# Gather-completion semaphores of the general edge-sum path: one shared counter replaced by one per gathered buffer

A Trainium2 kernel in raw Bass, reviewed for correctness before it was run.

## The reference

~~~python
import numpy as np
import jax
import jax.numpy as jnp
def _softmax(x, axis=-1):
    return jax.nn.softmax(x, axis=axis)
def _gelu(x):
    return jax.nn.gelu(x, approximate=True)
def _silu(x):
    return jax.nn.silu(x)
def _sigmoid(x):
    return jax.nn.sigmoid(x)
def _layernorm(x, axis=-1, eps=1e-05):
    m = jnp.mean(x, axis=axis, keepdims=True)
    v = jnp.var(x, axis=axis, keepdims=True)
    return (x - m) / jnp.sqrt(v + eps)
def _scatter_add(tgt, idx, src, axis=0):
    return tgt.at[idx].add(src)
def _segment_sum(src, seg, n):
    return jax.ops.segment_sum(src, seg, n)
kernel_name = 'mk_gnn_resnorm_d1_gnn_r64_a16d61'
def setup_inputs(seed: int=0):
    np.random.seed(seed)
    _w = jnp.asarray
    def _rec_inputs():
        import jax
        import jax.numpy as jnp
        _gk = jax.random.key(seed)
        x = -0.0003713 + 1 * jax.random.normal(jax.random.fold_in(_gk, 1), (50000, 256), jnp.float32)
        _s = jax.random.randint(jax.random.fold_in(_gk, 2), (12500,), 0, 50000, jnp.int32)
        _d = jax.random.randint(jax.random.fold_in(_gk, 3), (12500,), 0, 50000, jnp.int32)
        _loop = jnp.arange(50000, dtype=jnp.int32)
        src = jnp.concatenate([_s, _d, _loop])
        dst = jnp.concatenate([_d, _s, _loop])
        _o = jnp.argsort(dst, stable=True)
        src = src[_o]
        dst = dst[_o]
        return (x, src, dst)
    x, src, dst = _rec_inputs()
    def _L0_gnn_setup():
        import jax, jax.numpy as jnp
        import numpy as np
        N_NODES = 50000
        def _gcn_layer(h_in, W, b, src, dst, norm_edge, n_nodes):
            h = h_in @ W
            msg = h[src] * norm_edge[:, None]
            agg = jax.ops.segment_sum(msg, dst, num_segments=n_nodes)
            return agg + b
        key = jax.random.key(seed)
        ks = jax.random.split(key, 8)
        n, c_in, c_out = (N_NODES, 256, 256)
        hid = 2 * c_out
        E = 12500
        x = jax.random.normal(ks[0], (n, c_in), dtype=jnp.float32)
        edge_index = jax.random.randint(ks[1], (2, E), 0, n, dtype=jnp.int64)
        def glorot(k, fan_in, fan_out):
            s = jnp.sqrt(6.0 / (fan_in + fan_out)).astype(jnp.float32)
            return jax.random.uniform(k, (fan_in, fan_out), jnp.float32, -s, s)
        return {'x': x, 'edge_index': edge_index, 'W1': glorot(ks[2], c_in, hid), 'b1': jnp.zeros((hid,), jnp.float32), 'W2': glorot(ks[3], hid, hid), 'b2': jnp.zeros((hid,), jnp.float32), 'W3': glorot(ks[4], hid, c_out), 'b3': jnp.zeros((c_out,), jnp.float32)}
    _L0_gnn_all = _L0_gnn_setup()
    _L0_gnn_in = {k: v for k, v in _L0_gnn_all.items() if k in ('W1', 'b1', 'W2', 'b2', 'W3', 'b3')}
    del _L0_gnn_all
    return {'x': x, 'src': src, 'dst': dst, 'L0_gnn_W1': _L0_gnn_in['W1'], 'L0_gnn_b1': _L0_gnn_in['b1'], 'L0_gnn_W2': _L0_gnn_in['W2'], 'L0_gnn_b2': _L0_gnn_in['b2'], 'L0_gnn_W3': _L0_gnn_in['W3'], 'L0_gnn_b3': _L0_gnn_in['b3']}
def reference(x, src, dst, L0_gnn_W1, L0_gnn_b1, L0_gnn_W2, L0_gnn_b2, L0_gnn_W3, L0_gnn_b3):
    import jax
    import jax.numpy as jnp
    def _L0_gnn_ref(x, edge_index, W1, b1, W2, b2, W3, b3):
        import jax, jax.numpy as jnp
        import numpy as np
        N_NODES = 50000
        def _gcn_layer(h_in, W, b, src, dst, norm_edge, n_nodes):
            h = h_in @ W
            msg = h[src] * norm_edge[:, None]
            agg = jax.ops.segment_sum(msg, dst, num_segments=n_nodes)
            return agg + b
        n = x.shape[0]
        loops = jnp.arange(n, dtype=edge_index.dtype)
        src = jnp.concatenate([edge_index[0], loops])
        dst = jnp.concatenate([edge_index[1], loops])
        deg = jax.ops.segment_sum(jnp.ones_like(dst, dtype=x.dtype), dst, num_segments=n)
        dinv = jnp.where(deg > 0, jax.lax.rsqrt(deg), 0.0)
        norm_edge = dinv[src] * dinv[dst]
        h = x
        for W, b in ((W1, b1), (W2, b2), (W3, b3)):
            h = jax.nn.relu(_gcn_layer(h, W, b, src, dst, norm_edge, n))
        return h
    edge_index = jnp.stack([src, dst])
    x = _layernorm(x + _L0_gnn_ref(x, edge_index, L0_gnn_W1, L0_gnn_b1, L0_gnn_W2, L0_gnn_b2, L0_gnn_W3, L0_gnn_b3), axis=-1)
    return x
_drawn_inputs = setup_inputs
def setup_inputs(seed=0):
    import zlib
    import numpy as np
    out = dict(_drawn_inputs(seed))
    spreads = {'L0_gnn_b1': (0.0, 0.1), 'L0_gnn_b2': (0.0, 0.1), 'L0_gnn_b3': (0.0, 0.1)}
    factors = {}
    for name, (base, spread) in spreads.items():
        noise = np.random.default_rng([zlib.crc32(name.encode()), seed]).standard_normal(out[name].shape)
        drawn = base * np.exp(spread * noise) if base else spread * noise
        out[name] = jnp.asarray(drawn.astype(out[name].dtype))
    for name, factor in factors.items():
        out[name] = (out[name] * factor).astype(out[name].dtype)
    return out
~~~

## The kernel before

This version passed the check below.

Parts that the change does not touch are left out, as marked.

~~~python
from contextlib import ExitStack
import concourse.bass as bass
from concourse import mybir
ALU = mybir.AluOpType
ACT = mybir.ActivationFunctionType
AX = mybir.AxisListType
F32 = mybir.dt.float32
F32R = mybir.dt.float32r
BF16 = mybir.dt.bfloat16
I32 = mybir.dt.int32
P = 128
TS = 4
BLK = 250
WIN = 2 * BLK
SLOTS = 128
ROUNDS = 14
RELBIT = 16
CHUNK = 125
EPS = 1e-5
FAR = 1000000.0
def gnn_kernel(nc, x, src, dst, W1, b1, W2, b2, W3, b3, out):
    N, C = x.shape
    E = src.shape[0]
    H = W1.shape[1]
    NS = -(-N // (TS * P))
    NT = NS * TS
    NP = NT * P
    NB = E // BLK
    NCH = E // CHUNK
    KC, KH = C // P, H // P
    TAIL = N - (NS - 1) * TS * P
    TF, TR = TAIL // P, TAIL % P
    assert E % BLK == 0 and E % CHUNK == 0 and N < 1 << RELBIT and NS <= P
    assert TR % 16 == 0 and TR and H == 512 and C == 256
    def dram(name, shape, dt=F32):
        return nc.dram_tensor(name, shape, dt, kind="Internal").ap()
# ... lines 37 to 44 left out
    def sb(ctx, name, shape, dt=F32):
        return ctx.enter_context(nc.sbuf_tensor(name, shape, dt))
    def ps(ctx, name, shape, dt=F32):
        return ctx.enter_context(nc.psum_tensor(name, shape, dt))
    def sem(name):
        return top.enter_context(nc.semaphore(name))
    with top:
# ... lines 52 to 69 left out
        def make_slots():
            with ExitStack() as ctx:
# ... lines 72 to 129 left out
                def _(pool):
# ... lines 131 to 133 left out
                    pool.iota(node_id[:], [[P, NT]], base=0, channel_multiplier=1,
                              allow_small_or_imprecise_dtypes=True).then_inc(iotas_ready, 1)
                    pool.memset(win_dst_i[:], 0)
                    pool.memset(win_src_i[:], 0).then_inc(iotas_ready, 1)
                    pool.wait_ge(iotas_ready, 2)
                    pool.wait_ge(blocks_ready, 1)
                    for edges, window, done in ((dst, win_dst_i, dst_windows), (src, win_src_i, src_windows)):
                        blocks = edges.rearrange("(b k) -> b k", k=BLK)
                        for g in range(TS):
                            for h in range(2):
                                pool.indirect_dma_start(
                                    window[0:NS, g, h * BLK:(h + 1) * BLK], None, blocks,
                                    bass.IndirectOffsetOnAxis(ap=block_i[0:NS, h, g:g + 1], axis=0),
                                    bounds_check=NB - 1, oob_is_err=False).then_inc(done, 16)
                @block.scalar
                def _(act):
# ... lines 150 to 158 left out
                def _(pe):
                    pe.wait_ge(first_ready, 1)
                    pe.matmul(ps_first[:], ones_f[0:1, :], first_f[:], start=True, stop=True).then_inc(first_spread, 1)
                    pe.wait_ge(stats_ready, 1)
                    pe.matmul(ps_stats[:], ones_f[:], stats[:], start=True, stop=True).then_inc(stats_summed, 1)
                    pe.wait_ge(keys_ready, 1)
                    for g in range(TS):
# ... lines 166 to 168 left out
                def _(dve):
                    count = [0]
                    def link(ins):
                        count[0] += 1
                        ins.then_inc(prep_chain, 1)
                        dve.wait_ge(prep_chain, count[0])
                    dve.memset(bias_f[:], 0.0).then_inc(zeros_ready, 1)
                    dve.memset(eps_col[:], EPS)
# ... lines 177 to 252 left out
        def make_degrees():
            with ExitStack() as ctx:
# ... lines 255 to 272 left out
                def _(sp):
                    sp.wait_ge(counted_zeroed, 1)
                    general = sp.value_load(general_flag[0:1, 0:1], min_val=0, max_val=1)
                    with sp.If(general == 1):
                        sp.dma_start(counted[0:NS], count_table.rearrange("(s g p) o -> s g (p o)", g=TS, p=P)).then_inc(general_loaded, 16)
                        sp.wait_ge(general_loaded, 16)
                    sp.sem_inc(counts_present, 1)
                    sp.wait_ge(dinv_copied, 2)
                    for k, table in enumerate((dinv_table, weight_table)):
                        sp.dma_start(table.rearrange("(s g p) o -> s g (p o)", g=TS, p=P), turned[0:NS, k]).then_inc(tables_stored, 16)
                    sp.wait_ge(tables_stored, 32)
                @block.vector
                def _(dve):
                    count = [0]
                    def link(ins):
                        count[0] += 1
                        ins.then_inc(degree_chain, 1)
                        dve.wait_ge(degree_chain, count[0])
                    dve.memset(counted[:], 0.0).then_inc(counted_zeroed, 1)
                    dve.memset(ones_b[:], 1.0).then_inc(ones_b_ready, 1)
# ... lines 293 to 324 left out
                def _(pe):
                    pe.wait_ge(ones_b_ready, 1)
                    with pe.Fori(0, NS // 2) as i:
                        for q in range(2):
                            pe.wait_ge(hot_ready, 2 * i + q + 1)
                            for g in range(TS):
                                last = pe.matmul(ps_count[:, bass.ds(2 * TS * i + TS * q + g, 1)], one_hot[:, q, g, :], ones_b[:],
                                                 start=True, stop=True)
                            last.then_inc(tiles_counted, 1)
                    pe.wait_ge(counts_present, 1)
# ... lines 335 to 342 left out
        def loops(body):
            supers = body // TS
            def exists(i, k):
                return not isinstance(i, int) or 0 <= body * i + k < NT
            def follows(i, k, n):
                return not isinstance(i, int) or body * i + k >= n
            def tile_loop(engine, step, ahead=0, behind=0):
                plain, end = 2 if behind else 1, (NT - ahead) // body
                for k in range(-ahead, 0):
                    step(0, k)
                for m in range(plain * body):
                    step(m // body, m % body)
                with engine.Fori(plain, end) as i:
                    for k in range(body):
                        step(i, k)
                for m in range(end * body, NT + behind):
                    step(end, m - end * body)
            def super_loop(engine, step, plain=1):
                end = (NS - 1) // supers
                for n in range(plain * supers):
                    step(n // supers, n % supers)
                with engine.Fori(plain, end) as i:
                    for j in range(supers):
                        step(i, j)
                for n in range(end * supers, NS):
                    step(end, n - end * supers)
            return exists, follows, tile_loop, super_loop
        def super_rows(table, s):
            return table[bass.ds(s * TS * P, TS * P), :].rearrange("(j p) c -> p j c", p=P)
        LAST = (NS - 1) * TS * P
        def load_tail(sp, buffer, table, loaded, tail_loaded):
            sp.dma_start(buffer[0:TR, TF, :], table[LAST + TF * P:N, :]).then_inc(tail_loaded, 16)
            sp.wait_ge(tail_loaded, 16)
            sp.dma_start(buffer[:, 0:TF, :], table[LAST:LAST + TF * P, :].rearrange("(j p) c -> p j c", p=P)).then_inc(loaded, 16)
        edges_loaded, sums_cleared, constants_ready = sem("edges_loaded"), sem("sums_cleared"), sem("constants_ready")
        wide_ready, wide_turned, equal_ready = sem("wide_ready"), sem("wide_turned"), sem("equal_ready")
        repeats_ready, count_ready, write_ready = sem("repeats_ready"), sem("count_ready"), sem("write_ready")
        chunk_gathered, rows_scaled, new_ready = sem("chunk_gathered"), sem("rows_scaled"), sem("new_ready")
        total_ready, chunk_scattered, pool_step = sem("total_ready"), sem("chunk_scattered"), sem("pool_step")
        def general_sums(tag, turn, width, table, weighted, sums, gathers_before):
            with ExitStack() as ctx:
                src_all = sb(ctx, f"src_all_{tag}", [CHUNK, NCH], I32)
                dst_all = sb(ctx, f"dst_all_{tag}", [CHUNK, NCH], I32)
                dst_f = sb(ctx, f"dst_f_{tag}", [CHUNK, NCH])
                zeros = sb(ctx, f"zeros_{tag}", [P, TS, width])
                before = sb(ctx, f"before_{tag}", [CHUNK, CHUNK])
                dst_wide = sb(ctx, f"dst_wide_{tag}", [CHUNK, CHUNK])
                equal = sb(ctx, f"equal_{tag}", [CHUNK, CHUNK])
                repeats = sb(ctx, f"repeats_{tag}", [CHUNK, CHUNK])
                n_before = sb(ctx, f"n_before_{tag}", [CHUNK, 1])
                src_col = sb(ctx, f"src_col_{tag}", [CHUNK, 1], I32)
                dst_col = sb(ctx, f"dst_col_{tag}", [CHUNK, 1], I32)
                write_col = sb(ctx, f"write_col_{tag}", [CHUNK, 2], I32)
                rows = sb(ctx, f"rows_{tag}", [CHUNK, width])
                row_weight = sb(ctx, f"row_weight_{tag}", [CHUNK, 1])
                old = sb(ctx, f"old_{tag}", [CHUNK, width])
                total = sb(ctx, f"total_{tag}", [CHUNK, width])
                ps_dst = ps(ctx, f"ps_dst_{tag}", [CHUNK, CHUNK])
                ps_new = ps(ctx, f"ps_new_{tag}", [CHUNK, width])
                n_gathers = 1 + (table is not None) + weighted
                chunk0 = turn * NCH
                block = ctx.enter_context(nc.Block())
                @block.sync
                def _(sp):
                    general = sp.value_load(general_flag[0:1, 0:1], min_val=0, max_val=1)
                    with sp.If(general == 1):
                        sp.dma_start(src_all[:], src.rearrange("(p c) -> p c", p=CHUNK)).then_inc(edges_loaded, 16)
                        sp.dma_start(dst_all[:], dst.rearrange("(p c) -> p c", p=CHUNK)).then_inc(edges_loaded, 16)
                        sp.wait_ge(constants_ready, 2 * turn + 1)
                        with sp.Fori(0, NS) as s:
                            sp.dma_start(sums[bass.ds(s * TS * P, TS * P), :].rearrange("(p j) c -> p j c", p=P), zeros[:]).then_inc(sums_cleared, 16)
                        sp.wait_ge(sums_cleared, 16 * NS * (turn + 1))
                @block.gpsimd
                def _(pool):
                    general = pool.value_load(general_flag[0:1, 0:1], min_val=0, max_val=1)
                    bounds = {n: pool.to_reg(n - 1) for n in (N, NP)}
                    def gather(buffer, source, n, index):
                        pool.indirect_dma_start(buffer, None, source, bass.IndirectOffsetOnAxis(ap=index, axis=0),
                                                bounds_check=bounds[n], oob_is_err=False).then_inc(chunk_gathered, 16)
                    with pool.If(general == 1):
                        pool.wait_ge(sums_cleared, 16 * NS * (turn + 1))
                        with pool.Fori(0, NCH // 2) as i:
                            for k in range(2):
                                pool.wait_ge(write_ready, chunk0 + 2 * i + k + 1)
                                pool.sem_inc(pool_step, 1)
                                if table is not None:
                                    gather(rows[:], table, N, src_col[:])
                                if weighted:
                                    gather(row_weight[:], dinv_table, NP, src_col[:])
                                gather(old[:], sums, NP, dst_col[:])
                                pool.wait_ge(total_ready, chunk0 + 2 * i + k + 1)
                                pool.sem_inc(pool_step, 1)
                                pool.indirect_dma_start(sums, bass.IndirectOffsetOnAxis(ap=write_col[:, k:k + 1], axis=0), total[:], None,
                                                        bounds_check=bounds[NP], oob_is_err=False).then_inc(chunk_scattered, 16)
                                pool.wait_ge(chunk_scattered, 16 * (chunk0 + 2 * i + k + 1))
                                pool.sem_inc(pool_step, 1)
                @block.vector
                def _(dve):
                    general = dve.value_load(general_flag[0:1, 0:1], min_val=0, max_val=1)
                    with dve.If(general == 1):
                        dve.memset(rows[:], 1.0)
                        dve.tensor_scalar(before[:], iota_free[0:CHUNK, 0:CHUNK], iota_part[0:CHUNK, :], None, ALU.is_lt)
                        dve.memset(zeros[:], 0.0).then_inc(constants_ready, 1)
                        dve.wait_ge(edges_loaded, 32 * (turn + 1))
                        dve.tensor_copy(dst_f[:], dst_all[:]).then_inc(constants_ready, 1)
                        dve.wait_ge(constants_ready, 2 * turn + 2)
                        with dve.Fori(0, NCH // 2) as i:
                            for k in range(2):
                                c = 2 * i + k
                                this_dst = dst_f[:, bass.ds(c, 1)]
                                dve.tensor_copy(dst_wide[:], this_dst.to_broadcast([CHUNK, CHUNK])).then_inc(wide_ready, 1)
                                dve.tensor_copy(src_col[:], src_all[:, bass.ds(c, 1)])
                                dve.tensor_copy(dst_col[:], dst_all[:, bass.ds(c, 1)])
                                dve.wait_ge(wide_turned, chunk0 + c + 1)
                                dve.tensor_scalar(equal[:], ps_dst[:], this_dst, None, ALU.is_equal).then_inc(equal_ready, 1)
                                dve.wait_ge(equal_ready, chunk0 + c + 1)
                                dve.tensor_tensor(repeats[:], equal[:], before[:], ALU.mult).then_inc(repeats_ready, 1)
                                dve.wait_ge(repeats_ready, chunk0 + c + 1)
                                dve.tensor_reduce(n_before[:], repeats[:], AX.X, ALU.add).then_inc(count_ready, 1)
                                dve.wait_ge(count_ready, chunk0 + c + 1)
                                dve.scalar_tensor_tensor(write_col[:, k:k + 1], n_before[:], FAR, this_dst, ALU.mult, ALU.add).then_inc(write_ready, 1)
                                dve.wait_ge(chunk_gathered, 16 * (gathers_before + n_gathers * (c + 1)))
                                if weighted:
                                    dve.tensor_scalar(rows[:], rows[:], row_weight[:], None, ALU.mult).then_inc(rows_scaled, 1)
                                dve.wait_ge(new_ready, chunk0 + c + 1)
                                dve.tensor_tensor(total[:], ps_new[:], old[:], ALU.add).then_inc(total_ready, 1)
                @block.tensor
                def _(pe):
                    general = pe.value_load(general_flag[0:1, 0:1], min_val=0, max_val=1)
                    with pe.If(general == 1):
                        with pe.Fori(0, NCH // 2) as i:
                            for k in range(2):
                                c = 2 * i + k
                                pe.wait_ge(wide_ready, chunk0 + c + 1)
                                pe.transpose(ps_dst[:], dst_wide[:], ident[0:CHUNK, 0:CHUNK]).then_inc(wide_turned, 1)
                                pe.wait_ge(equal_ready, chunk0 + c + 1)
                                if weighted:
                                    pe.wait_ge(rows_scaled, c + 1)
                                else:
                                    pe.wait_ge(chunk_gathered, 16 * (gathers_before + n_gathers * (c + 1)))
                                pe.matmul(ps_new[:], equal[:], rows[:], start=True, stop=True).then_inc(new_ready, 1)
        def layer1():
            body, RS = 16, 16 // TS
            exists, follows, tile_loop, super_loop = loops(body)
            with ExitStack() as ctx:
                x_in = sb(ctx, "x_in", [P, RS, TS, C])
                slot_rows = sb(ctx, "slot_rows", [P, RS, TS, C])
                slot_weight = sb(ctx, "slot_weight", [P, RS, TS])
                index = sb(ctx, "index", [P, RS, TS], I32)
                pick = sb(ctx, "pick", [P, 4, P])
                scaled = sb(ctx, "scaled", [P, 2, C])
                mixed = sb(ctx, "mixed", [P, 2, C])
                turned_hi = sb(ctx, "turned_hi", [P, 2, KC, P], F32R)
                turned_lo = sb(ctx, "turned_lo", [P, 2, KC, P], F32R)
                dinv_super = sb(ctx, "dinv_super", [P, RS, TS])
                h1_out = sb(ctx, "h1_out", [P, RS, TS, H])
                ps_sum = ps(ctx, "ps_sum", [P, 2, 512])
                ps_turn = ps(ctx, "ps_turn", [P, 2, 512])
                ps_h = ps(ctx, "ps_h", [P, 2, H])
                x_loaded = [sem(f"x_loaded_{j}") for j in range(RS)]
                x_tail_loaded = sem("x_tail_loaded")
                rows_gathered = [sem(f"rows_gathered_{k}") for k in range(body)]
                h1_stored = [sem(f"h1_stored_{j}") for j in range(RS)]
                buffer_free = sem("buffer_free")
                index_ready, buffers_zeroed, pick_ready = sem("index_ready"), sem("buffers_zeroed"), sem("pick_ready")
                sum_ready, scaled_ready, mixed_ready = sem("sum_ready"), sem("scaled_ready"), sem("mixed_ready")
                turn_ready, hi_ready, lo_ready = sem("turn_ready"), sem("hi_ready"), sem("lo_ready")
                product_ready, h1_ready = sem("product_ready"), sem("h1_ready")
                dinv_super_ready = sem("dinv_super_ready")
                block = ctx.enter_context(nc.Block())
                @block.sync
                def _(sp):
                    def step(i, j):
                        if follows(i, j * TS, body):
                            sp.wait_ge(mixed_ready, body * i + TS * (j - RS + 1))
                        if isinstance(i, int) and RS * i + j == NS - 1:
                            load_tail(sp, x_in[:, j % RS], x, x_loaded[j % RS], x_tail_loaded)
                        else:
                            sp.dma_start(x_in[:, j % RS], super_rows(x, RS * i + j)).then_inc(x_loaded[j % RS], 16)
                        if follows(i, j * TS, 2 * TS):
                            store(i, j - 2)
                    def store(i, j):
                        sp.wait_ge(h1_ready, body * i + TS * (j + 1))
                        sp.dma_start(super_rows(h1_table, RS * i + j), h1_out[:, j % RS]).then_inc(h1_stored[j % RS], 16)
                    super_loop(sp, step)
                    store(0, NS - 2)
# ... lines 529 to 532 left out
                def _(pool):
                    general = pool.value_load(general_flag[0:1, 0:1], min_val=0, max_val=1)
                    bounds = {rows: pool.to_reg(rows - 1) for rows in (N, NP)}
                    pool.memset(slot_weight[:], 0.0)
                    pool.memset(slot_rows[:], 0.0).then_inc(buffers_zeroed, 1)
                    pool.wait_ge(buffers_zeroed, 1)
                    def gather_super(i, j, table, rows):
                        pool.wait_ge(index_ready, RS * i + j + 1)
                        for g in range(TS):
# ... lines 542 to 544 left out
                            pool.sem_inc(buffer_free, 1)
                            for buffer, source, n in ((slot_rows[:, j % RS, g, :], table, rows), (slot_weight[:, j % RS, g:g + 1], weight_table, NP)):
                                pool.indirect_dma_start(buffer, None, source, bass.IndirectOffsetOnAxis(ap=index[:, j % RS, g:g + 1], axis=0),
                                                        bounds_check=bounds[n], oob_is_err=False).then_inc(rows_gathered[k % body], 16)
                    def step(i, j):
                        if follows(i, j * TS, body):
                            pool.wait_ge(sum_ready, body * i + TS * (j - RS + 1))
                        pool.tensor_copy(index[:, j % RS], slot_src[:, bass.ds(body * i + TS * j, TS)]).then_inc(index_ready, 1)
                        with pool.If(general == 1):
                            gather_super(i, j, sum_half, NP)
                        with pool.Else():
                            gather_super(i, j, x, N)
# ... lines 557 to 625 left out
                def _(pe):
                    def sum_slots(i, k):
# ... lines 628 to 630 left out
                        if follows(i, k, 2):
                            pe.wait_ge(scaled_ready, body * i + k - 1)
                        pe.matmul(ps_sum[:, k % 2, 0:C], pick[:, k % 4], slot_rows[:, k // TS % RS, k % TS], start=True, stop=True).then_inc(sum_ready, 1)
                    def turn(i, k):
                        if not exists(i, k):
                            return
# ... lines 637 to 642 left out
                    def product(i, k):
                        if not exists(i, k):
                            return
                        if follows(i, k, 2):
                            pe.wait_ge(h1_ready, body * i + k - 1)
                        pe.matmul(ps_h[:, k % 2], ones_rows[:, 0:P], bias12[:, 0, :], start=True, stop=False)
                        pe.wait_ge(lo_ready, body * i + k + 1)
                        for c in range(KC):
                            pe.matmul(ps_h[:, k % 2], turned_hi[:, k % 2, c], w1[0][:, c], start=False, stop=False)
                            pe.matmul(ps_h[:, k % 2], turned_hi[:, k % 2, c], w1[1][:, c], start=False, stop=False)
                            last = pe.matmul(ps_h[:, k % 2], turned_lo[:, k % 2, c], w1[0][:, c], start=False, stop=(c == KC - 1))
                        last.then_inc(product_ready, 1)
                    def step(i, k):
                        sum_slots(i, k + 2)
                        turn(i, k + 1)
                        product(i, k)
                    tile_loop(pe, step, ahead=2)
        def layer2():
            body, RS = 8, 8 // TS
            exists, follows, tile_loop, super_loop = loops(body)
            with ExitStack() as ctx:
                h_in = sb(ctx, "h_in", [P, 2, TS, H])
                slot_rows = sb(ctx, "slot_rows2", [P, 2, TS, H])
                index = sb(ctx, "index2", [P, 2, TS], I32)
                pick = sb(ctx, "pick2", [P, 2, P], F32R)
                slots_hi = sb(ctx, "slots_hi", [P, 2, H], F32R)
# ... lines 669 to 694 left out
                def _(sp):
                    def step(i, j):
                        if follows(i, j * TS, body):
                            sp.wait_ge(mixed_ready, body * i + TS * (j - RS + 1))
                        sp.dma_start(h_in[:, j % RS], super_rows(h1_table, RS * i + j)).then_inc(h_loaded[j % RS], 16)
                        if follows(i, j * TS, 3 * TS):
                            store(i, j - 3)
                    def store(i, j):
                        sp.wait_ge(z_ready, body * i + TS * (j + 1))
                        sp.dma_start(super_rows(z_table, RS * i + j), z_out[:, j % RS]).then_inc(z_stored[j % RS], 16)
                    super_loop(sp, step, plain=2)
                    for s in range(NS - 3, NS):
# ... lines 707 to 710 left out
                def _(pool):
# ... lines 712 to 714 left out
                    pool.wait_ge(buffers_zeroed, 1)
                    def gather_super(i, j, table, rows):
                        pool.wait_ge(index_ready, RS * i + j + 1)
                        pool.sem_inc(buffer_free, 1)
                        for g in range(TS):
                            pool.indirect_dma_start(slot_rows[:, j % RS, g, :], None, table, bass.IndirectOffsetOnAxis(ap=index[:, j % RS, g:g + 1], axis=0),
                                                    bounds_check=bounds[rows], oob_is_err=False).then_inc(rows_gathered[j % RS], 16)
                    def step(i, j):
                        if follows(i, j * TS, body):
                            pool.wait_ge(slots_lo_ready, body * i + TS * (j - RS + 1))
                        pool.tensor_copy(index[:, j % RS], slot_src[:, bass.ds(body * i + TS * j, TS)]).then_inc(index_ready, 1)
                        with pool.If(general == 1):
                            gather_super(i, j, sum_table, NP)
# ... lines 728 to 834 left out
                def _(pe):
                    def sum_slots(i, k):
# ... lines 837 to 842 left out
                        pe.matmul(ps_sum[:, k % 2], pick[:, k % 2], slots_hi[:, k % 2], start=True, stop=False)
                        pe.matmul(ps_sum[:, k % 2], pick[:, k % 2], slots_lo[:, k % 2], start=False, stop=True).then_inc(sum_ready, 1)
                    def turn(i, k):
                        if not exists(i, k):
                            return
# ... lines 848 to 868 left out
                    def product3(i, k):
# ... lines 870 to 876 left out
                        for c in range(KH):
                            pe.matmul(ps_z[:, k % 2, 0:C], hidden_hi[:, q, c, nodes], w3[0][:, c], start=(c == 0), stop=False)
                            pe.matmul(ps_z[:, k % 2, 0:C], hidden_hi[:, q, c, nodes], w3[1][:, c], start=False, stop=False)
                            last = pe.matmul(ps_z[:, k % 2, 0:C], hidden_lo[:, q, c, nodes], w3[0][:, c], start=False, stop=(c == KH - 1))
                        last.then_inc(z_product_ready, 1)
                    def step(i, k):
                        sum_slots(i, k + 2)
                        turn(i, k + 1)
                        product(i, k - TS)
                        product3(i, k - 2 * TS)
                    tile_loop(pe, step, ahead=2, behind=2 * TS)
        def layer3():
            body, RS = 16, 16 // TS
            exists, follows, tile_loop, super_loop = loops(body)
            with ExitStack() as ctx:
                x_in = sb(ctx, "x_in3", [P, RS, TS, C])
                z_in = sb(ctx, "z_in", [P, RS, TS, C])
                slot_rows = sb(ctx, "slot_rows3", [P, RS, TS, C])
                index = sb(ctx, "index3", [P, RS, TS], I32)
                pick = sb(ctx, "pick3", [P, 4, P])
                own = sb(ctx, "own", [P, P])
# ... lines 898 to 923 left out
                def _(sp):
                    def step(i, j):
                        if follows(i, j * TS, body):
                            sp.wait_ge(y_ready, body * i + TS * (j - RS + 1))
                        sp.dma_start(z_in[:, j % RS], super_rows(z_table, RS * i + j)).then_inc(z_loaded[j % RS], 16)
                        if isinstance(i, int) and RS * i + j == NS - 1:
                            load_tail(sp, x_in[:, j % RS], x, x_loaded[j % RS], x_tail_loaded)
                        else:
                            sp.dma_start(x_in[:, j % RS], super_rows(x, RS * i + j)).then_inc(x_loaded[j % RS], 16)
                        if follows(i, j * TS, body):
# ... lines 934 to 948 left out
                def _(pool):
                    general = pool.value_load(general_flag[0:1, 0:1], min_val=0, max_val=1)
                    bounds = {rows: pool.to_reg(rows - 1) for rows in (N, NP)}
                    pool.memset(slot_rows[:], 0.0).then_inc(buffers_zeroed, 1)
                    pool.wait_ge(buffers_zeroed, 1)
                    def gather_super(i, j, table, rows):
                        pool.wait_ge(index_ready, RS * i + j + 1)
                        for g in range(TS):
# ... lines 957 to 959 left out
                            pool.sem_inc(buffer_free, 1)
                            pool.indirect_dma_start(slot_rows[:, j % RS, g, :], None, table, bass.IndirectOffsetOnAxis(ap=index[:, j % RS, g:g + 1], axis=0),
                                                    bounds_check=bounds[rows], oob_is_err=False).then_inc(rows_gathered[k % body], 16)
                    def step(i, j):
                        if follows(i, j * TS, body):
                            pool.wait_ge(sum_ready, body * i + TS * (j - RS + 1))
                        pool.tensor_copy(index[:, j % RS], slot_src[:, bass.ds(body * i + TS * j, TS)]).then_inc(index_ready, 1)
                        with pool.If(general == 1):
                            gather_super(i, j, sum_half, NP)
                        with pool.Else():
                            gather_super(i, j, z_table, N)
                    super_loop(pool, step)
                @block.tensor
                def _(pe):
                    def step(i, k):
# ... lines 975 to 977 left out
                        if follows(i, k, 4):
                            pe.wait_ge(layer_ready, body * i + k - 3)
                        pe.matmul(ps_sum[:, k % 4, 0:C], own[:], z_in[:, q, g], start=True, stop=False)
                        pe.wait_ge(rows_gathered[k % body], 16 * (i + k // body + 1))
                        pe.wait_ge(pick_ready, body * i + k + 1)
                        pe.matmul(ps_sum[:, k % 4, 0:C], pick[:, k % 4], slot_rows[:, q, g], start=False, stop=True).then_inc(sum_ready, 1)
                    pe.wait_ge(own_ready, 1)
                    tile_loop(pe, step)
# ... lines 986 to 1038 left out
                        dve.reciprocal(rstd[:, q], std[:, q]).then_inc(rstd_ready, 1)
                    def shift_of(i, k):
                        if not exists(i, k) or k % TS != TS - 1:
                            return
                        q = k // TS % RS
                        dve.wait_ge(rstd_ready, RS * i + k // TS + 1)
                        dve.scalar_tensor_tensor(shift[:, q], twice_mean[:, q], -0.5, rstd[:, q], ALU.mult, ALU.mult).then_inc(shift_ready, 1)
                    def step(i, k):
                        make_pick(i, k + 3)
                        add_bias(i, k)
                        add_residual(i, k - 1)
                        statistics(i, k - 2)
                        join_parts(i, k - 3)
                        join_variance(i, k - 3)
                        reciprocal_std(i, k - 4)
                        shift_of(i, k - 4)
                    dve.tensor_scalar(own[:], ident[:], own_factor[:], None, ALU.mult).then_inc(own_ready, 1)
                    tile_loop(dve, step, ahead=3, behind=4)
                @block.scalar
                def _(act):
                    def step(i, k):
                        if not exists(i, k) or k % TS != TS - 1:
                            return
                        q = k // TS % RS
                        act.wait_ge(variance_ready, RS * i + k // TS + 1)
                        if follows(i, k, body):
                            act.wait_ge(rstd_ready, RS * i + k // TS - RS + 1)
                        act.activation(std[:, q], variance[:, q], ACT.Sqrt, bias=eps_col[:], scale=1.0 / C).then_inc(std_ready, 1)
                        act.wait_ge(shift_ready, RS * i + k // TS + 1)
                        if follows(i, k, body):
                            act.wait_ge(out_stored[q], 16 * (i + k // body))
                        for g in range(TS):
                            act.activation(rows_out[:, q, g], y[:, q, g], ACT.Identity, bias=shift[:, q, g:g + 1],
                                           scale=rstd[:, q, g:g + 1]).then_inc(out_ready, 1)
                    tile_loop(act, step)
        make_slots()
        general_sums("count", 0, 1, None, False, count_table, 0)
        make_degrees()
        general_sums("one", 1, C, x, True, sum_half, NCH)
        layer1()
        general_sums("two", 2, H, h1_table, False, sum_table, 4 * NCH)
        layer2()
        general_sums("three", 3, C, z_table, False, sum_half, 6 * NCH)
        layer3()
_INS = ["x", "src", "dst", "L0_gnn_W1", "L0_gnn_b1", "L0_gnn_W2", "L0_gnn_b2", "L0_gnn_W3", "L0_gnn_b3"]
def kernel(**inputs):
    import numpy as np
    import concourse.bacc as bacc
    from concourse.bass_utils import run_bass_kernel_spmd
    nc = bacc.Bacc("TRN2", target_bir_lowering=False, num_devices=1)
    arrays, args = {}, []
    for name in _INS:
        a = np.ascontiguousarray(inputs[name])
        arrays[f"in_{name}"] = a
        args.append(nc.dram_tensor(f"in_{name}", a.shape, mybir.dt.from_np(a.dtype), kind="ExternalInput").ap())
    args.append(nc.dram_tensor("out_rows", inputs["x"].shape, F32, kind="ExternalOutput").ap())
    gnn_kernel(nc, *args)
    r = run_bass_kernel_spmd(nc, [arrays], core_ids=[0])
    return r.results[0]["out_rows"]
~~~

## The change

The fallback path `general_sums` walks the edge list in chunks of 125. For each chunk it gathers feature rows, optional row weights and the old sums by indirect DMA. The change gives each of these gathers its own semaphore in place of the shared `chunk_gathered`. The bookkeeping becomes simpler: `gathers_before` and `n_gathers` give way to `chunk0` and a `rows_before` offset, and, outside the weighted call "one", the matmul no longer has to wait for the gather of the old sums.

~~~diff
--- before.py
+++ after.py
@@ -376,11 +376,12 @@
             sp.dma_start(buffer[:, 0:TF, :], table[LAST:LAST + TF * P, :].rearrange("(j p) c -> p j c", p=P)).then_inc(loaded, 16)
         edges_loaded, sums_cleared, constants_ready = sem("edges_loaded"), sem("sums_cleared"), sem("constants_ready")
         wide_ready, wide_turned, equal_ready = sem("wide_ready"), sem("wide_turned"), sem("equal_ready")
         repeats_ready, count_ready, write_ready = sem("repeats_ready"), sem("count_ready"), sem("write_ready")
-        chunk_gathered, rows_scaled, new_ready = sem("chunk_gathered"), sem("rows_scaled"), sem("new_ready")
+        chunk_rows_gathered, chunk_weights_gathered, old_gathered = sem("chunk_rows_gathered"), sem("chunk_weights_gathered"), sem("old_gathered")
+        rows_scaled, new_ready = sem("rows_scaled"), sem("new_ready")
         total_ready, chunk_scattered, pool_step = sem("total_ready"), sem("chunk_scattered"), sem("pool_step")
-        def general_sums(tag, turn, width, table, weighted, sums, gathers_before):
+        def general_sums(tag, turn, width, table, weighted, sums, rows_before=0):
             with ExitStack() as ctx:
                 src_all = sb(ctx, f"src_all_{tag}", [CHUNK, NCH], I32)
                 dst_all = sb(ctx, f"dst_all_{tag}", [CHUNK, NCH], I32)
                 dst_f = sb(ctx, f"dst_f_{tag}", [CHUNK, NCH])
@@ -398,9 +399,8 @@
                 old = sb(ctx, f"old_{tag}", [CHUNK, width])
                 total = sb(ctx, f"total_{tag}", [CHUNK, width])
                 ps_dst = ps(ctx, f"ps_dst_{tag}", [CHUNK, CHUNK])
                 ps_new = ps(ctx, f"ps_new_{tag}", [CHUNK, width])
-                n_gathers = 1 + (table is not None) + weighted
                 chunk0 = turn * NCH
                 block = ctx.enter_context(nc.Block())
                 @block.sync
                 def _(sp):
@@ -415,22 +415,22 @@
                 @block.gpsimd
                 def _(pool):
                     general = pool.value_load(general_flag[0:1, 0:1], min_val=0, max_val=1)
                     bounds = {n: pool.to_reg(n - 1) for n in (N, NP)}
-                    def gather(buffer, source, n, index):
+                    def gather(buffer, source, n, index, done):
                         pool.indirect_dma_start(buffer, None, source, bass.IndirectOffsetOnAxis(ap=index, axis=0),
-                                                bounds_check=bounds[n], oob_is_err=False).then_inc(chunk_gathered, 16)
+                                                bounds_check=bounds[n], oob_is_err=False).then_inc(done, 16)
                     with pool.If(general == 1):
                         pool.wait_ge(sums_cleared, 16 * NS * (turn + 1))
                         with pool.Fori(0, NCH // 2) as i:
                             for k in range(2):
                                 pool.wait_ge(write_ready, chunk0 + 2 * i + k + 1)
                                 pool.sem_inc(pool_step, 1)
                                 if table is not None:
-                                    gather(rows[:], table, N, src_col[:])
+                                    gather(rows[:], table, N, src_col[:], chunk_rows_gathered)
                                 if weighted:
-                                    gather(row_weight[:], dinv_table, NP, src_col[:])
-                                gather(old[:], sums, NP, dst_col[:])
+                                    gather(row_weight[:], dinv_table, NP, src_col[:], chunk_weights_gathered)
+                                gather(old[:], sums, NP, dst_col[:], old_gathered)
                                 pool.wait_ge(total_ready, chunk0 + 2 * i + k + 1)
                                 pool.sem_inc(pool_step, 1)
                                 pool.indirect_dma_start(sums, bass.IndirectOffsetOnAxis(ap=write_col[:, k:k + 1], axis=0), total[:], None,
                                                         bounds_check=bounds[NP], oob_is_err=False).then_inc(chunk_scattered, 16)
@@ -460,10 +460,13 @@
                                 dve.wait_ge(repeats_ready, chunk0 + c + 1)
                                 dve.tensor_reduce(n_before[:], repeats[:], AX.X, ALU.add).then_inc(count_ready, 1)
                                 dve.wait_ge(count_ready, chunk0 + c + 1)
                                 dve.scalar_tensor_tensor(write_col[:, k:k + 1], n_before[:], FAR, this_dst, ALU.mult, ALU.add).then_inc(write_ready, 1)
-                                dve.wait_ge(chunk_gathered, 16 * (gathers_before + n_gathers * (c + 1)))
+                                dve.wait_ge(old_gathered, 16 * (chunk0 + c + 1))
+                                if table is not None:
+                                    dve.wait_ge(chunk_rows_gathered, 16 * (rows_before + c + 1))
                                 if weighted:
+                                    dve.wait_ge(chunk_weights_gathered, 16 * (c + 1))
                                     dve.tensor_scalar(rows[:], rows[:], row_weight[:], None, ALU.mult).then_inc(rows_scaled, 1)
                                 dve.wait_ge(new_ready, chunk0 + c + 1)
                                 dve.tensor_tensor(total[:], ps_new[:], old[:], ALU.add).then_inc(total_ready, 1)
                 @block.tensor
@@ -477,10 +480,10 @@
                                 pe.transpose(ps_dst[:], dst_wide[:], ident[0:CHUNK, 0:CHUNK]).then_inc(wide_turned, 1)
                                 pe.wait_ge(equal_ready, chunk0 + c + 1)
                                 if weighted:
                                     pe.wait_ge(rows_scaled, c + 1)
-                                else:
-                                    pe.wait_ge(chunk_gathered, 16 * (gathers_before + n_gathers * (c + 1)))
+                                elif table is not None:
+                                    pe.wait_ge(chunk_rows_gathered, 16 * (rows_before + c + 1))
                                 pe.matmul(ps_new[:], equal[:], rows[:], start=True, stop=True).then_inc(new_ready, 1)
         def layer1():
             body, RS = 16, 16 // TS
             exists, follows, tile_loop, super_loop = loops(body)
@@ -1071,15 +1074,15 @@
                             act.activation(rows_out[:, q, g], y[:, q, g], ACT.Identity, bias=shift[:, q, g:g + 1],
                                            scale=rstd[:, q, g:g + 1]).then_inc(out_ready, 1)
                     tile_loop(act, step)
         make_slots()
-        general_sums("count", 0, 1, None, False, count_table, 0)
+        general_sums("count", 0, 1, None, False, count_table)
         make_degrees()
-        general_sums("one", 1, C, x, True, sum_half, NCH)
+        general_sums("one", 1, C, x, True, sum_half)
         layer1()
-        general_sums("two", 2, H, h1_table, False, sum_table, 4 * NCH)
+        general_sums("two", 2, H, h1_table, False, sum_table, rows_before=NCH)
         layer2()
-        general_sums("three", 3, C, z_table, False, sum_half, 6 * NCH)
+        general_sums("three", 3, C, z_table, False, sum_half, rows_before=2 * NCH)
         layer3()
 _INS = ["x", "src", "dst", "L0_gnn_W1", "L0_gnn_b1", "L0_gnn_W2", "L0_gnn_b2", "L0_gnn_W3", "L0_gnn_b3"]
 def kernel(**inputs):
     import numpy as np
~~~

## The check

The check is the build for the chip, then a run in the instruction-level simulator with its race detector on. The run must end, and the outputs must be finite and agree with the reference within bounds. The ways it can end:

A. it passes
B. a data race: two accesses to the same memory (SBUF, PSUM or DRAM) that nothing orders, a PSUM bank conflict among them
C. a semaphore race: a wait that different increments can meet, or an increment or clear that is not ordered with a wait and can change what the wait sees
D. deadlock or hang: instructions wait on each other for ever, whether the build finds the cycle, the simulator stops, or the run times out
E. NaN or inf turns up in an output or on the way
F. wrong values: finite, but they differ from the reference by more than the check allows
G. a read of memory that was never written or still holds another tile's data, or an access out of bounds
H. the build refuses the kernel: no space, an operand or instruction that the hardware rules do not allow, or a check of the builder such as low-precision accumulation
I. the chip stops the program with an error

## The review, before the run

Sizes: E = 2·12500 + 50000 = 75000, so NCH = 600. `Fori(0, NCH // 2)` runs 300 trips of two chunks, and NS = 98.

**Counts, the riskiest part.**
- `old_gathered`: every call gathers `old` once per chunk. Turn t therefore starts at 16·600·t, and `16 * (chunk0 + c + 1)` with `chunk0 = turn * NCH` matches. The last value is 38,400.
- `chunk_rows_gathered`: "count" passes `table=None` and issues none. "one" starts at 0, "two" at NCH and "three" at 2·NCH. The call sites pass the default, `rows_before=NCH` and `rows_before=2 * NCH`. The last value is 28,800.
- `chunk_weights_gathered` and `rows_scaled`: only "one" is weighted, so `16 * (c + 1)` and `c + 1` are right without an offset.
- The replaced counter reached 16·8·600 = 76,800; the new ones stay far lower.

**Semaphore ordering.** Each new semaphore has at most one DMA in flight. The next rows or weights gather is issued after `pool.wait_ge(write_ready, ...)` of the next chunk. DVE raises that only after `dve.wait_ge(new_ready, chunk0 + c + 1)`, so after PE's wait on the rows semaphore as well. The next `old` gather also follows `total_ready`, after DVE's own waits. No later increment can satisfy an earlier wait.

**`rows`.**
- In "count" PE now has no gather wait at all. It reads the 1.0 written by `dve.memset(rows[:], 1.0)`.
- That memset precedes DVE's wait on `constants_ready` and the copy that raises `wide_ready`, on which PE waits. No DMA writes `rows` in that call.
- In "one" the in-place scaling waits for rows and weights, and PE waits for `rows_scaled`.
- In "two" and "three" PE waits directly for the rows gather.

**`ps_new`, the place that deserves the least trust.** Dropping the gather wait in "count" removes the path DVE → Pool → DMA → PE that kept matmul c+1 behind DVE's read of chunk c.
- The next trip's `wide_ready` and `equal_ready` come from DVE instructions that follow `dve.tensor_tensor(total[:], ps_new[:], old[:], ALU.add)`, and PE waits on both.
- This relies on a later DVE increment covering earlier DVE instructions. The version before relied on the same thing, as `src_col` and `dst_col` reach Pool only through `write_ready`.

**`old` and `total`.**
- DVE waits for `old_gathered` before the add.
- `old` is overwritten only by a gather behind the next `write_ready`, which follows the add.
- `total` is rewritten only after the next `old_gathered`. Pool issues that gather after `pool.wait_ge(chunk_scattered, ...)`, so the scatter has finished reading `total`, and its DRAM write precedes the next gather from `sums`.

**`equal`, `dst_wide`, `ps_dst`, `write_col`.** Their waits are unchanged, except that DVE's reuse of `write_col` now stands behind `old_gathered` in place of `chunk_gathered`. `equal` is rewritten only after DVE has seen `new_ready`.

**Deadlock.** Pool issues all gathers for a chunk before it waits for `total_ready`. DVE needs those gathers and `new_ready`; PE needs `equal_ready` and rows or scaled rows. There is no cycle. At the end of each block every gather has been awaited by DVE and the last scatter by Pool.

**Build.**
- Two more semaphores are allocated and never released, because `sem` enters `top`. The visible lists suggest fewer than 200 in all, against the 256 on the core (the Trainium skill's front page), of which some are reserved. Some of the declarations are not shown.
- The register expressions have the same form as existing ones, including a zero integer on the left.
- The removed names are gone from the definition, both consumers and all four calls. No tile, shape, dtype or arithmetic changes.

**Coverage.** The changed instructions stand under `If(general == 1)`. With about 64 random edges per 128-node tile and 128 slots, the drawn input very probably takes the other branch. The flag's computation is not shown, but the trace above holds on both branches.

Chances: A 93%, B 2%, C 1.5%, D 1%, E 0.3%, F 0.5%, G 0.4%, H 1.2%, I 0.1%.

Forecast: A.

## The result

The version passed the check.

## Why

The run decides only the outcome. The reasons below are read from the code.

**Counts.** E = 75,000 edges in chunks of 125 give NCH = 600, walked as 300 trips of two chunks. The old-sums gather happens in all four calls, so turn t starts from 9,600·t. `dve.wait_ge(old_gathered, 16 * (chunk0 + c + 1))` with `chunk0 = turn * NCH` therefore matches.

The rows gather stands under `if table is not None:`, so "count" issues none. "one", "two" and "three" start at 0, 9,600 and 19,200, which the default, `rows_before=NCH` and `rows_before=2 * NCH` say. The weights gather happens in "one" alone, so `16 * (c + 1)` needs no offset.

Slips here would have gone two ways (not run, and only where `general == 1`):
- With `chunk0` in the rows wait, the first chunk of "one" would wait for 9,616 while only 16 can arrive: a hang.
- With `rows_before` left at 0 in "two", the counter would already stand at 9,600. Every wait of that call would pass at once, and PE could read `rows` while its gather is in flight.

**One gather in flight per semaphore.** Pool issues the next chunk's gathers after `pool.wait_ge(write_ready, chunk0 + 2 * i + k + 1)`. DVE raises that after the previous chunk's `dve.wait_ge(new_ready, chunk0 + c + 1)`. By then DVE and PE have made their waits on the finished chunk, and the matmul has read `rows`. A later gather cannot fill an earlier count.

**Each consumer still waits for what it reads.**
- The scaling of `rows` follows both the rows and the weights wait.
- PE waits for `rows_scaled` in "one", and for the rows gather in "two" and "three".
- The add into `total` follows the `old_gathered` wait.

**PE's dropped wait in "count".** The matmul reads only `equal` and the constant `rows`. `dve.memset(rows[:], 1.0)` comes before the DVE copy that raises `wide_ready`, and PE waits on that.

The old wait also kept the next matmul behind DVE's read of `ps_new`. `pe.wait_ge(equal_ready, chunk0 + c + 1)` still does so. That increment comes from a DVE instruction queued after the previous chunk's `dve.tensor_tensor(total[:], ps_new[:], old[:], ALU.add)`. It also waits for `wide_turned`, which needs a DVE copy queued after that add.

**What stays open.** The general code was built. Whether the run entered it is not shown, because the flag's computation is left out. About 64 random edges per 128-node tile against `SLOTS = 128` suggest that it did not. If so, the pass says nothing about these waits at run time, and the count argument stands alone.

## On a chip

In "count" the next matmul into `ps_new` is ordered behind DVE's read only through later DVE completions; in the other calls the gather waits still lead back to `total_ready`, the add's own increment. This is read from the code, and no chip run is shown. The Trainium skill's page "PSUM — Partial Sum Buffer" says that two engines on one bank and quadrant at the same time raise an error, so a chip run that enters the general path is what would test this ordering.

## The review in hindsight

The forecast was right. The main step of the trace was the count of each semaphore per call: "every call gathers `old` once per chunk" against "issues none" for the rows in "count". That shows why one offset is `chunk0` and another is `rows_before`, and why the weights need none.

The second useful step was to ask what PE's removed wait had ordered besides its stated purpose. The review found the reuse of `ps_new` and a DVE increment that still covers it. It might have added that `equal_ready` stands behind the `wide_turned` wait as well, though that too rests on a DVE completion after the add, and that the removed path ran through `total_ready`, the add's own increment.

It also said that the drawn input very probably takes the other branch. The pass is therefore weaker support for the review's trace than its 93% for A might suggest. No real flaw stands out; the total of semaphores is an estimate and is given as one.

## What to carry to other kernels

When one shared completion counter is split into several, recount every new counter from zero over all calls: a gather that some calls skip can need a different offset from one that every call makes. When a wait is removed, list every access it ordered, reuse of the output buffer included, and name the remaining wait that orders each. Ask whether the tested input enters the changed branch before taking a pass as proof of it.
